# A change to a kernel

A Trainium2 kernel in raw Bass. Each change is traced through the code before it is run; then its result is given, and at the end why.

## The inputs

The reference program's inputs, by name, type and shape:

~~~text
L0_attn_hidden_states: float32 [4, 1024, 256]
L0_attn_in_proj_w: float32 [4, 1024, 256]
L0_attn_conv_w: float32 [4, 512, 4]
L0_attn_conv_b: float32 [4, 512]
L0_attn_x_proj_w: float32 [4, 48, 512]
L0_attn_dt_proj_w: float32 [4, 512, 16]
L0_attn_dt_proj_b: float32 [4, 512]
L0_attn_A_log: float32 [4, 512, 16]
L0_attn_D_param: float32 [4, 512]
L0_attn_out_proj_w: float32 [4, 256, 512]
L0_attn_norm_w: float32 [4, 256]
L0_attn_norm_f_w: float32 [256]
L0_ffn_w1_w: float32 [1024, 256]
L0_ffn_w1_s: float32 [1024]
L0_ffn_w2_w: float32 [1024, 256]
L0_ffn_w2_s: float32 [1024]
L0_ffn_h1_w: float32 [1024, 1024]
L0_ffn_h1_s: float32 [1024]
L0_ffn_h2_w: float32 [1024, 1024]
L0_ffn_h2_s: float32 [1024]
L0_ffn_w3_w: float32 [256, 1024]
L0_ffn_w3_s: float32 [256]
~~~

## The kernel

This version passes the check below. Parts that the changes do not touch are left out, as marked.

~~~python
from contextlib import ExitStack
import concourse.bass as bass
from concourse import mybir
ALU = mybir.AluOpType
ACT = mybir.ActivationFunctionType
F32 = mybir.dt.float32
P = 128
BATCH, LENGTH, DIM = 4, 1024, 256
LAYERS, STATES, TAPS = 4, 16, 4
INNER = 2 * DIM
RANK = DIM // 16
HIDDEN = 1024
EPS = 1e-5
TOK = 512
NT = TOK // P
DC = DIM // P
EC = INNER // P
HC = HIDDEN // P
HALVES = LENGTH // TOK
GROUP = 4
NG = STATES // GROUP
STEPS = NG * EC
XD = RANK + 2 * STATES
PAIR = 2
ROUNDS = BATCH * LAYERS
PER_PAIR = PAIR * LAYERS
SLOTS = ROUNDS + (BATCH // PAIR) * PAIR
V_NORM = 0
V_CONV = V_NORM + DC
V_CBIAS = V_CONV + EC * TAPS
V_DTBIAS = V_CBIAS + EC
V_SKIP = V_DTBIAS + EC
V_ALL = V_SKIP + EC
def past(count):
    return not isinstance(count, int) or count > 0
def slot_of(rnd):
    return rnd + PAIR * (rnd // PER_PAIR)
def layer_of(rnd):
    return (rnd % PER_PAIR) // PAIR
def rows(slot, half):
    return bass.ds(slot * LENGTH + half * TOK, TOK)
def tokens_view(dram_rows):
    return dram_rows.rearrange("(t p) d -> p t d", p=P)
# ... lines 44 to 48 left out
def normalise_input(nc, x, residual):
    units = BATCH * HALVES
    with ExitStack() as ctx:
        def sb(name, shape):
            return ctx.enter_context(nc.sbuf_tensor(name, shape, F32))
        def sem(name):
            return ctx.enter_context(nc.semaphore(name))
# ... lines 56 to 59 left out
        var = [sb(f"pre_var{h}", [P, NT]) for h in range(2)]
        root = [sb(f"pre_root{h}", [P, NT]) for h in range(2)]
        rstd = [sb(f"pre_rstd{h}", [P, NT]) for h in range(2)]
        loaded = [sem(f"pre_loaded{h}") for h in range(2)]
# ... lines 64 to 66 left out
        var_done = sem("pre_var_done")
        root_done = sem("pre_root_done")
        rstd_done = sem("pre_rstd_done")
        y_done = sem("pre_y_done")
        block = ctx.enter_context(nc.Block())
        @block.sync
        def _(sp):
            for u in range(units):
                h = u % 2
                if u >= 2:
                    sp.wait_ge(y_done, NT * (u - 1))
                sp.dma_start(xin[h][:], tokens_view(x[bass.ds(u * TOK, TOK), :])).then_inc(loaded[h], 16)
        @block.gpsimd
        def _(pool):
            for u in range(units):
                h = u % 2
                seq, half = u // HALVES, u % HALVES
                slot = slot_of(PER_PAIR * (seq // PAIR) + seq % PAIR)
                pool.wait_ge(y_done, NT * (u + 1))
                pool.dma_start(tokens_view(residual[rows(slot, half), :]), yout[h][:]).then_inc(stored[h], 16)
            for h in range(2):
                pool.wait_ge(stored[h], 16 * (units // 2))
        @block.scalar
        def _(act):
            for u in range(units):
                h = u % 2
                act.wait_ge(var_done, u + 1)
                act.activation(root[h][:], var[h][:], ACT.Sqrt).then_inc(root_done, 1)
        @block.vector
        def _(dve):
            for u in range(units):
                h = u % 2
                dve.wait_ge(loaded[h], 16 * (u // 2 + 1))
                for t in range(NT):
                    dve.bn_stats(stats[h][:, t, :], xin[h][:, t, :]).then_inc(stats_done, 1)
# ... lines 102 to 105 left out
                if u >= 2:
                    dve.wait_ge(root_done, u - 1)
                dve.tensor_scalar(var[h][:], moments[h][:, :, 1], EPS, None, ALU.add).then_inc(var_done, 1)
                dve.wait_ge(root_done, u + 1)
                dve.reciprocal(rstd[h][:], root[h][:]).then_inc(rstd_done, 1)
                dve.wait_ge(rstd_done, u + 1)
                if u >= 2:
                    dve.wait_ge(stored[h], 16 * (u // 2))
                for t in range(NT):
                    dve.tensor_scalar(yout[h][:, t, :], xin[h][:, t, :], moments[h][:, t, 0:1],
                                      rstd[h][:, t:t + 1], ALU.subtract, ALU.mult).then_inc(y_done, 1)
def mamba_layers(nc, residual, w_in, w_x, w_dt, w_out, vectors, a_log):
    with ExitStack() as ctx:
        def sb(name, shape):
            return ctx.enter_context(nc.sbuf_tensor(name, shape, F32))
        def sem(name):
            return ctx.enter_context(nc.semaphore(name))
# ... lines 123 to 156 left out
        ysum = [ctx.enter_context(nc.psum_tensor(f"ysum{c}", [P, TOK], F32)) for c in range(EC)]
        pq = [ctx.enter_context(nc.psum_tensor(f"pq{i}", [P, TOK], F32)) for i in range(2)]
        pp = [ctx.enter_context(nc.psum_tensor(f"pp{i}", [P, TOK], F32)) for i in range(2)]
# ... lines 160 to 171 left out
        scan_done, hlast_saved, hc_made = sem("scan_done"), sem("hlast_saved"), sem("hc_made")
# ... lines 173 to 177 left out
        block = ctx.enter_context(nc.Block())
# ... lines 179 to 209 left out
            def store(j, h):
                w = 2 * j + h
                sp.wait_ge(r_made, 2 * (w + 1))
                sp.dma_start(tokens_view(residual[rows(slot_of(j) + PAIR, h), :]), r_c[:]).then_inc(r_stored, 16)
            def stage(j, h, first=False, last=False):
                u = 2 * j + h
                if not first:
                    load_rc(j + h - 1, 1 - h)
                if not last:
                    load_ra(j + h, 1 - h)
                if h == 1 and not last:
                    load_alog(j + 1)
                if not first:
                    store(j + h - 1, 1 - h)
                if h == 0:
                    if not first:
                        sp.wait_ge(out_full, 2 * u)
                    sp.dma_start(wout[:], w_out[layer_of(j)].rearrange("(c p) d -> p c d", p=P)).then_inc(wout_loaded, 16)
                    if not isinstance(j, int) or j + 1 < ROUNDS:
                        load_prep_weights(j + 1)
# ... lines 230 to 713 left out
        def _(pool):
            def normalise(j, h):
                v = 2 * j + h
                pool.wait_ge(sq_made, NT * (v + 1))
                if past(v):
                    pool.wait_ge(hn_made, v)
                pool.tensor_tensor(msq[:], sq[:], per_dim[:], ALU.mult).then_inc(rs_made, 1)
                pool.wait_ge(rs_made, 3 * v + 1)
                pool.tensor_tensor(msq[:], msq[:], eps[:], ALU.add).then_inc(rs_made, 1)
                pool.wait_ge(rs_made, 3 * v + 2)
                pool.tensor_tensor(rs[:], msq[:], neg_half[:], ALU.pow).then_inc(rs_made, 1)
                pool.wait_ge(rs_made, 3 * v + 3)
                pool.tensor_tensor(r_a[:], r_a[:], rs[:].rearrange("p (t a) -> p t a", a=1).to_broadcast([P, NT, DIM]),
                                   ALU.mult).then_inc(hn_made, 1)
# ... lines 728 to 737 left out
            def inject(u, h, k):
# ... lines 739 to 745 left out
                pool.tensor_tensor(hx[c][:], dtu[h][:, c:c + 1, :].to_broadcast([P, GROUP, TOK]), b_all[g % 2][:],
                                   ALU.mult).then_inc(inject_made, 1)
            def stage(j, h, first=False, last=False):
                u = 2 * j + h
                jv, hv = j + h, 1 - h
                for k in range(STEPS):
                    inject(u, h, k)
                    if not last:
                        if k == 2:
                            normalise(jv, hv)
                        if k == 3:
                            lead(jv, hv)
            make_identity(pool, ident, ident_made)
            for tile, value in ((neg_half, -0.5), (eps, EPS), (per_dim, 1.0 / DIM), (zeros, 0.0)):
                pool.memset(tile[:], value).then_inc(ident_made, 1)
            pool.wait_ge(ident_made, 6)
            normalise(0, 0)
# ... lines 763 to 770 left out
def feed_forward(nc, x, residual, norm_f, w1, w2, h1, h2, w3, scales, w3_scale, out):
    units = BATCH * HALVES
    LN_ATT, LN_IN, LN_OUT = range(3)
    GATE, UP, MID1, MID2 = range(4)
    with ExitStack() as ctx:
        def sb(name, shape):
            return ctx.enter_context(nc.sbuf_tensor(name, shape, F32))
        def psum(name):
            return ctx.enter_context(nc.psum_tensor(name, [P, TOK], F32))
        def sem(name):
            return ctx.enter_context(nc.semaphore(name))
# ... lines 782 to 784 left out
        w1_sb = sb("w1_sb", [P, DC, HIDDEN])
        w2_sb = sb("w2_sb", [P, DC, HIDDEN])
        h1_sb = sb("h1_sb", [P, HC, HIDDEN])
        h2_sb = sb("h2_sb", [P, HC, HIDDEN])
        w3_sb = sb("w3_sb", [P, HC, DIM])
        sc_sb = sb("sc_sb", [P, 4, HC])
# ... lines 791 to 797 left out
        yT = sb("f_yT", [P, DC, TOK])
        ha = sb("f_ha", [P, HC, TOK])
        hb = sb("f_hb", [P, HC, TOK])
        hc = sb("f_hc", [P, HC, TOK])
# ... lines 802 to 807 left out
        var = [sb(f"f_var{i}", [P, NT]) for i in range(3)]
        rstd = [sb(f"f_rstd{i}", [P, NT]) for i in range(3)]
        pm = [psum(f"pm{i}") for i in range(4)]
        pt = [psum(f"pt{i}") for i in range(2)]
        po = [psum(f"po{i}") for i in range(2)]
        made = sem("f_made")
        w12_loaded, h1_loaded, h2_loaded, w3_loaded = (sem(f"f_{n}_loaded") for n in ("w12", "h1", "h2", "w3"))
        small_loaded = sem("f_small_loaded")
# ... lines 816 to 823 left out
        yT_full, yT_made = sem("f_yT_full"), sem("f_yT_made")
        gate_full, up_full, mid1_full, mid2_full = (sem(f"f_{n}_full") for n in ("gate", "up", "mid1", "mid2"))
        silu_made, ha_made, hb_made, hc_made = (sem(f"f_{n}_made") for n in ("silu", "ha", "hb", "hc"))
        o_full, o_scaled, o_normed, o_made = (sem(f"f_{n}") for n in ("o_full", "o_scaled", "o_normed", "o_made"))
        block = ctx.enter_context(nc.Block())
        def res_rows(u):
# ... lines 830 to 833 left out
        def _(sp):
            def load(u):
                if past(u):
                    sp.wait_ge(x1_made, u)
                sp.dma_start(r_in[:], tokens_view(residual[res_rows(u), :])).then_inc(r_loaded, 16)
                sp.dma_start(x_in[:], tokens_view(x[bass.ds(u * TOK, TOK), :])).then_inc(x_loaded, 16)
            def store(u):
                sp.wait_ge(o_made, u + 1)
                sp.dma_start(tokens_view(out[bass.ds(u * TOK, TOK), :]), o_sb[:]).then_inc(out_stored, 16)
            load(0)
            sp.dma_start(w1_sb[:], w1.rearrange("(c p) o -> p c o", p=P)).then_inc(w12_loaded, 16)
            sp.dma_start(w2_sb[:], w2.rearrange("(c p) o -> p c o", p=P)).then_inc(w12_loaded, 16)
            sp.dma_start(h1_sb[:], h1.rearrange("(c p) o -> p c o", p=P)).then_inc(h1_loaded, 16)
            sp.dma_start(h2_sb[:], h2.rearrange("(c p) o -> p c o", p=P)).then_inc(h2_loaded, 16)
            sp.dma_start(w3_sb[:], w3.rearrange("(c p) o -> p c o", p=P)).then_inc(w3_loaded, 16)
# ... lines 849 to 853 left out
            store(units - 1)
            sp.wait_ge(out_stored, 16 * units)
        @block.tensor
        def _(pe):
            def transposes(u):
                pe.wait_ge(y_made, NT * (u + 1))
                if past(u):
                    pe.wait_ge(yT_made, DC * u)
                for c in range(DC):
                    for t in range(NT):
                        i = pe.transpose(pt[c][:, t * P:(t + 1) * P], y[:, t, c * P:(c + 1) * P], ident[:])
                    i.then_inc(yT_full, 1)
            def gated_layers(u):
                pe.wait_ge(yT_made, DC * (u + 1))
                pe.wait_ge(w12_loaded, 32)
                for o in range(HC):
                    gate, up = pm[2 * o % 4], pm[(2 * o + 1) % 4]
                    if o >= 2:
                        pe.wait_ge(ha_made, HC * u + o - 2 + 1)
                    elif past(u):
                        pe.wait_ge(hc_made, HC * u)
                    for w_sb, tile, full in ((w1_sb, gate, gate_full), (w2_sb, up, up_full)):
                        for k in range(DC):
                            i = pe.matmul(tile[:], w_sb[:, k, o * P:(o + 1) * P], yT[:, k, :],
                                          start=(k == 0), stop=(k == DC - 1))
                        i.then_inc(full, 1)
            def middle_layer(u, w_sb, loaded, src, src_made, out_taken, full):
                pe.wait_ge(src_made, HC * (u + 1))
                pe.wait_ge(loaded, 16)
                for o in range(HC):
                    if o >= 4:
                        pe.wait_ge(out_taken, HC * u + o - 4 + 1)
                    for k in range(HC):
                        i = pe.matmul(pm[o % 4][:], w_sb[:, k, o * P:(o + 1) * P], src[:, k, :],
                                      start=(k == 0), stop=(k == HC - 1))
                    i.then_inc(full, 1)
            def last_layer(u):
                pe.wait_ge(hc_made, HC * (u + 1))
                pe.wait_ge(w3_loaded, 16)
                if past(u):
                    pe.wait_ge(o_scaled, 2 * u)
                for half in range(2):
                    for t in range(2):
                        tok = (2 * half + t) * P
                        for k in range(HC):
                            i = pe.matmul(po[half][:, t * DIM:(t + 1) * DIM], hc[:, k, tok:tok + P], w3_sb[:, k, :],
                                          start=(k == 0), stop=(k == HC - 1))
                    i.then_inc(o_full, 1)
            def unit(u, last=False):
                gated_layers(u)
                middle_layer(u, h1_sb, h1_loaded, ha, ha_made, hb_made, mid1_full)
                if not last:
                    transposes(u + 1)
                middle_layer(u, h2_sb, h2_loaded, hb, hb_made, hc_made, mid2_full)
                last_layer(u)
            pe.wait_ge(made, 2)
            transposes(0)
            with pe.Fori(0, units - 1) as u:
                unit(u)
            unit(units - 1, last=True)
        @block.scalar
        def _(act):
            def squares(u):
                act.wait_ge(r_loaded, 16 * (u + 1))
                if past(u):
                    act.wait_ge(yT_full, DC * u)
                    act.wait_ge(msq_made, 2 * u)
                for t in range(NT):
                    act.activation(y[:, t, :], r_in[:, t, :], ACT.Square,
                                   accum_out=sq[:, t:t + 1]).then_inc(sq_made, 1)
            def take_yT(u):
                if past(u):
                    act.wait_ge(up_full, HC * u)
                for c in range(DC):
                    act.wait_ge(yT_full, DC * u + c + 1)
                    act.activation(yT[:, c, :], pt[c][:], ACT.Copy).then_inc(yT_made, 1)
            def unit(u, last=False):
                if past(u):
                    act.wait_ge(mid1_full, HC * u)
                for o in range(HC):
                    act.wait_ge(gate_full, HC * u + o + 1)
                    act.activation(ha[:, o, :], pm[2 * o % 4][:], ACT.Silu,
                                   scale=sc_sb[:, GATE, o:o + 1]).then_inc(silu_made, 1)
                if not last:
                    squares(u + 1)
                if past(u):
                    act.wait_ge(mid2_full, HC * u)
                for o in range(HC):
                    act.wait_ge(mid1_full, HC * u + o + 1)
                    act.activation(hb[:, o, :], pm[o % 4][:], ACT.Gelu,
                                   scale=sc_sb[:, MID1, o:o + 1]).then_inc(hb_made, 1)
                if not last:
                    take_yT(u + 1)
                if past(u):
                    act.wait_ge(o_full, 2 * u)
                for o in range(HC):
                    act.wait_ge(mid2_full, HC * u + o + 1)
                    act.activation(hc[:, o, :], pm[o % 4][:], ACT.Gelu,
                                   scale=sc_sb[:, MID2, o:o + 1]).then_inc(hc_made, 1)
            act.dma_start(nf_sb[:], norm_f.rearrange("(a d) -> a d", a=1).to_broadcast([P, DIM])).then_inc(small_loaded, 16)
            act.dma_start(s3_sb[:], w3_scale.rearrange("(a d) -> a d", a=1).to_broadcast([P, DIM])).then_inc(small_loaded, 16)
            act.dma_start(sc_sb[:], scales).then_inc(small_loaded, 16)
            squares(0)
            take_yT(0)
            act.wait_ge(small_loaded, 48)
            with act.Fori(0, units - 1) as u:
                unit(u)
            unit(units - 1, last=True)
        @block.vector
        def _(dve):
            def moments(u, which, src):
                for t in range(NT):
                    dve.bn_stats(stats[which][:, t, :], src[:, t, :]).then_inc(stats_made[which], 1)
                dve.wait_ge(stats_made[which], NT * (u + 1))
                dve.tensor_copy(spare[:], s3_sb[:, 0:1])
                for t in range(NT):
                    dve.bn_aggr(mom[which][:, t, :], stats[which][:, t, :]).then_inc(mom_made[which], 1)
                dve.wait_ge(mom_made[which], NT * (u + 1))
                dve.tensor_scalar(var[which][:], mom[which][:, :, 1], EPS, None, ALU.add).then_inc(var_made[which], 1)
            def normalise(u, which, src, dst, done):
                dve.wait_ge(rstd_made[which], u + 1)
                for t in range(NT):
                    dve.tensor_scalar(dst[:, t, :], src[:, t, :], mom[which][:, t, 0:1], rstd[which][:, t:t + 1],
                                      ALU.subtract, ALU.mult).then_inc(done, 1)
            def prepare(u):
                dve.wait_ge(rms_made, u + 1)
                for t in range(NT):
                    dve.scalar_tensor_tensor(out=r_in[:, t, :], in0=r_in[:, t, :], scalar=rms[:, t:t + 1],
                                             in1=nf_sb[:], op0=ALU.mult, op1=ALU.mult).then_inc(att_scaled, 1)
                dve.wait_ge(att_scaled, NT * (u + 1))
                moments(u, LN_ATT, r_in)
                normalise(u, LN_ATT, r_in, r_in, att_normed)
                dve.wait_ge(att_normed, NT * (u + 1))
                dve.wait_ge(x_loaded, 16 * (u + 1))
                dve.tensor_tensor(x1_next[:], x_in[:], r_in[:], ALU.add).then_inc(x1_made, 1)
                dve.wait_ge(x1_made, u + 1)
                moments(u, LN_IN, x1_next)
                normalise(u, LN_IN, x1_next, y, y_made)
            def gated(u):
                for o in range(HC):
                    dve.wait_ge(silu_made, HC * u + o + 1)
                    dve.wait_ge(up_full, HC * u + o + 1)
                    dve.scalar_tensor_tensor(out=ha[:, o, :], in0=pm[(2 * o + 1) % 4][:],
                                             scalar=sc_sb[:, UP, o:o + 1], in1=ha[:, o, :],
                                             op0=ALU.mult, op1=ALU.mult).then_inc(ha_made, 1)
            def close(u):
                if past(u):
                    dve.wait_ge(out_stored, 16 * u)
                for half in range(2):
                    dve.wait_ge(o_full, 2 * u + half + 1)
                    dve.tensor_tensor(o_sb[:, 2 * half:2 * half + 2, :],
                                      po[half][:].rearrange("p (t d) -> p t d", d=DIM),
                                      s3_sb[:].rearrange("p (a d) -> p a d", a=1).to_broadcast([P, 2, DIM]),
                                      ALU.mult).then_inc(o_scaled, 1)
                dve.wait_ge(o_scaled, 2 * (u + 1))
                moments(u, LN_OUT, o_sb)
                normalise(u, LN_OUT, o_sb, o_sb, o_normed)
                dve.wait_ge(o_normed, NT * (u + 1))
                dve.tensor_tensor(o_sb[:], o_sb[:], x1[:], ALU.add).then_inc(o_made, 1)
            def move_x1(u):
                if past(u):
                    dve.wait_ge(o_made, u)
                dve.tensor_copy(x1[:], x1_next[:]).then_inc(x1_moved, 1)
                dve.wait_ge(x1_moved, u + 1)
            def unit(u, first=False, last=False):
                gated(u)
                if not first:
                    close(u - 1)
                move_x1(u)
                if not last:
                    prepare(u + 1)
            dve.wait_ge(small_loaded, 48)
            prepare(0)
            unit(0, first=True)
            with dve.Fori(1, units - 1) as u:
                unit(u)
            unit(units - 1, last=True)
            close(units - 1)
        @block.gpsimd
        def _(pool):
            def root(u, which):
                pool.wait_ge(var_made[which], u + 1)
                pool.tensor_tensor(rstd[which][:], var[which][:], neg_half[:], ALU.pow).then_inc(rstd_made[which], 1)
            def root_mean_square(u):
                pool.wait_ge(sq_made, NT * (u + 1))
                if past(u):
                    pool.wait_ge(rms_made, u)
                    pool.wait_ge(att_scaled, NT * u)
                pool.tensor_tensor(msq[:], sq[:], per_dim[:], ALU.mult).then_inc(msq_made, 1)
                pool.wait_ge(msq_made, 2 * u + 1)
                pool.tensor_tensor(msq[:], msq[:], eps[:], ALU.add).then_inc(msq_made, 1)
                pool.wait_ge(msq_made, 2 * u + 2)
                pool.tensor_tensor(rms[:], msq[:], neg_half[:], ALU.pow).then_inc(rms_made, 1)
            def unit(u, first=False, last=False):
                if not first:
                    root(u - 1, LN_OUT)
                if not last:
                    root_mean_square(u + 1)
                    root(u + 1, LN_ATT)
                    root(u + 1, LN_IN)
            make_identity(pool, ident, made)
            for tile, value in ((neg_half, -0.5), (eps, EPS), (per_dim, 1.0 / DIM)):
                pool.memset(tile[:], value).then_inc(made, 1)
            pool.wait_ge(made, 5)
            root_mean_square(0)
# ... lines 1059 to 1065 left out
def build(nc, x, w_in, w_x, w_dt, w_out, vectors, a_log, norm_f, w1, w2, h1, h2, w3, scales, w3_scale, out):
    residual = nc.dram_tensor("residual", [SLOTS * LENGTH, DIM], F32).ap()
    normalise_input(nc, x, residual)
    mamba_layers(nc, residual, w_in, w_x, w_dt, w_out, vectors, a_log)
    feed_forward(nc, x, residual, norm_f, w1, w2, h1, h2, w3, scales, w3_scale, out)
# ... lines 1071 to 1073 left out
def kernel(**inputs):
# ... lines 1075 to 1094 left out
    aps = {k: nc.dram_tensor(f"{k}_dram", v.shape, F32, kind="ExternalInput").ap() for k, v in arrays.items()}
    out = nc.dram_tensor("out_dram", (BATCH * LENGTH, DIM), F32, kind="ExternalOutput").ap()
# ... lines 1097 to 1100 left out
~~~

## The check

Each version is built for the chip and then run in the instruction-level simulator with its race detector on. The run must end, and the outputs must be finite and agree with the reference within bounds. A version can fail by a data race, a semaphore race, a deadlock, NaN or inf, wrong values, a read of memory that it has not written, or a refusal by the build. The simulator fills memory that was never written with NaN and refuses most reads of bytes that still belong to an earlier tile.

## Change 1, to the kernel above

~~~diff
--- before.py
+++ after.py
@@ -4,6 +4,8 @@
 ALU = mybir.AluOpType
 ACT = mybir.ActivationFunctionType
 F32 = mybir.dt.float32
+F32R = mybir.dt.float32r
+I32 = mybir.dt.int32
 P = 128
 BATCH, LENGTH, DIM = 4, 1024, 256
 LAYERS, STATES, TAPS = 4, 16, 4
@@ -46,8 +48,15 @@
     pool.wait_ge(made, 1)
     pool.affine_select(out=ident[:], in_=ident[:], compare_op=ALU.not_equal, fill=1.0, base=0,
                        pattern=[[-1, P]], channel_multiplier=1).then_inc(made, 1)
-def normalise_input(nc, x, residual):
+def normalise_input(nc, x, residual, weights, exact):
     units = BATCH * HALVES
+    cols = DC * HIDDEN
+    chunks = []
+    for w in weights:
+        rows_of_chunk = cols * P // w.shape[1]
+        chunks += [w[r:r + rows_of_chunk, :].rearrange("(c p) o -> p c o", p=P)
+                   for r in range(0, w.shape[0], rows_of_chunk)]
+    RING = 3
     with ExitStack() as ctx:
         def sb(name, shape):
             return ctx.enter_context(nc.sbuf_tensor(name, shape, F32))
@@ -60,6 +69,13 @@
         var = [sb(f"pre_var{h}", [P, NT]) for h in range(2)]
         root = [sb(f"pre_root{h}", [P, NT]) for h in range(2)]
         rstd = [sb(f"pre_rstd{h}", [P, NT]) for h in range(2)]
+        wt = [sb(f"pre_wt{i}", [P, cols]) for i in range(RING)]
+        rounded = [ctx.enter_context(nc.sbuf_tensor(f"pre_rounded{i}", [P, cols], F32R)) for i in range(2)]
+        lost = sb("pre_lost", [P, len(chunks)])
+        lost_sum = sb("pre_lost_sum", [P, 1])
+        ones = sb("pre_ones", [P, 1])
+        exact_sb = ctx.enter_context(nc.sbuf_tensor("pre_exact", [1, 1], I32))
+        lost_all = ctx.enter_context(nc.psum_tensor("pre_lost_all", [P, TOK], F32))
         loaded = [sem(f"pre_loaded{h}") for h in range(2)]
         stored = [sem(f"pre_stored{h}") for h in range(2)]
         stats_done = sem("pre_stats_done")
@@ -68,6 +84,10 @@
         root_done = sem("pre_root_done")
         rstd_done = sem("pre_rstd_done")
         y_done = sem("pre_y_done")
+        wt_loaded = [sem(f"pre_wt_loaded{i}") for i in range(RING)]
+        rounded_made, diff_made, lost_made = sem("pre_rounded_made"), sem("pre_diff_made"), sem("pre_lost_made")
+        ones_made, lost_all_made = sem("pre_ones_made"), sem("pre_lost_all_made")
+        exact_made, exact_stored = sem("pre_exact_made"), sem("pre_exact_stored")
         block = ctx.enter_context(nc.Block())
         @block.sync
         def _(sp):
@@ -76,24 +96,64 @@
                 if u >= 2:
                     sp.wait_ge(y_done, NT * (u - 1))
                 sp.dma_start(xin[h][:], tokens_view(x[bass.ds(u * TOK, TOK), :])).then_inc(loaded[h], 16)
+            sp.wait_ge(exact_made, 1)
+            sp.dma_start(exact, exact_sb[:]).then_inc(exact_stored, 16)
+            sp.wait_ge(exact_stored, 16)
+        @block.tensor
+        def _(pe):
+            pe.wait_ge(ones_made, 1)
+            pe.wait_ge(lost_made, len(chunks) + 1)
+            pe.matmul(lost_all[0:1, 0:1], lost_sum[:], ones[:], start=True, stop=True).then_inc(lost_all_made, 1)
         @block.gpsimd
         def _(pool):
-            for u in range(units):
+            def differ(i):
+                pool.wait_ge(rounded_made, i + 1)
+                pool.tensor_tensor(wt[i % RING][:], wt[i % RING][:], rounded[i % 2][:],
+                                   ALU.subtract).then_inc(diff_made, 1)
+            def store(u):
                 h = u % 2
                 seq, half = u // HALVES, u % HALVES
                 slot = slot_of(PER_PAIR * (seq // PAIR) + seq % PAIR)
                 pool.wait_ge(y_done, NT * (u + 1))
                 pool.dma_start(tokens_view(residual[rows(slot, half), :]), yout[h][:]).then_inc(stored[h], 16)
+            for i in range(len(chunks)):
+                if 2 <= i < units + 2:
+                    store(i - 2)
+                differ(i)
             for h in range(2):
                 pool.wait_ge(stored[h], 16 * (units // 2))
         @block.scalar
         def _(act):
-            for u in range(units):
-                h = u % 2
-                act.wait_ge(var_done, u + 1)
-                act.activation(root[h][:], var[h][:], ACT.Sqrt).then_inc(root_done, 1)
+            def load_chunk(i):
+                if i >= RING:
+                    act.wait_ge(lost_made, i - RING + 1)
+                act.dma_start(wt[i % RING][:].rearrange("p (c o) -> p c o", o=chunks[i].shape[2]),
+                              chunks[i]).then_inc(wt_loaded[i % RING], 16)
+            def add_up(i):
+                act.wait_ge(diff_made, i + 1)
+                act.activation(wt[i % RING][:], wt[i % RING][:], ACT.Abs,
+                               accum_out=lost[:, i:i + 1]).then_inc(lost_made, 1)
+            for i in range(RING):
+                load_chunk(i)
+            for i in range(len(chunks)):
+                if i < units:
+                    h = i % 2
+                    act.wait_ge(var_done, i + 1)
+                    act.activation(root[h][:], var[h][:], ACT.Sqrt).then_inc(root_done, 1)
+                act.wait_ge(wt_loaded[i % RING], 16 * (i // RING + 1))
+                if i >= 2:
+                    act.wait_ge(diff_made, i - 1)
+                act.activation(rounded[i % 2][:], wt[i % RING][:], ACT.Copy).then_inc(rounded_made, 1)
+                if i >= 1:
+                    add_up(i - 1)
+                    if i - 1 + RING < len(chunks):
+                        load_chunk(i - 1 + RING)
+            add_up(len(chunks) - 1)
+            act.wait_ge(lost_made, len(chunks))
+            act.activation(lost[:], lost[:], ACT.Copy, accum_out=lost_sum[:]).then_inc(lost_made, 1)
         @block.vector
         def _(dve):
+            dve.memset(ones[:], 1.0).then_inc(ones_made, 1)
             for u in range(units):
                 h = u % 2
                 dve.wait_ge(loaded[h], 16 * (u // 2 + 1))
@@ -114,6 +174,8 @@
                 for t in range(NT):
                     dve.tensor_scalar(yout[h][:, t, :], xin[h][:, t, :], moments[h][:, t, 0:1],
                                       rstd[h][:, t:t + 1], ALU.subtract, ALU.mult).then_inc(y_done, 1)
+            dve.wait_ge(lost_all_made, 1)
+            dve.tensor_scalar(exact_sb[:], lost_all[0:1, 0:1], 0.0, None, ALU.is_equal).then_inc(exact_made, 1)
 def mamba_layers(nc, residual, w_in, w_x, w_dt, w_out, vectors, a_log):
     with ExitStack() as ctx:
         def sb(name, shape):
@@ -768,7 +830,7 @@
                 stage(j, 1)
             stage(ROUNDS - 1, 0)
             stage(ROUNDS - 1, 1, last=True)
-def feed_forward(nc, x, residual, norm_f, w1, w2, h1, h2, w3, scales, w3_scale, out):
+def feed_forward(nc, x, residual, exact, norm_f, w1, w2, h1, h2, w3, scales, w3_scale, out):
     units = BATCH * HALVES
     LN_ATT, LN_IN, LN_OUT = range(3)
     GATE, UP, MID1, MID2 = range(4)
@@ -782,11 +844,6 @@
         ident = sb("f_ident", [P, P])
         neg_half, eps, per_dim = sb("f_neg_half", [P, NT]), sb("f_eps", [P, NT]), sb("f_per_dim", [P, NT])
         spare = sb("f_spare", [P, 1])
-        w1_sb = sb("w1_sb", [P, DC, HIDDEN])
-        w2_sb = sb("w2_sb", [P, DC, HIDDEN])
-        h1_sb = sb("h1_sb", [P, HC, HIDDEN])
-        h2_sb = sb("h2_sb", [P, HC, HIDDEN])
-        w3_sb = sb("w3_sb", [P, HC, DIM])
         sc_sb = sb("sc_sb", [P, 4, HC])
         s3_sb = sb("s3_sb", [P, DIM])
         nf_sb = sb("nf_sb", [P, DIM])
@@ -795,10 +852,17 @@
         x1_next = sb("f_x1_next", [P, NT, DIM])
         x1 = sb("f_x1", [P, NT, DIM])
         y = sb("f_y", [P, NT, DIM])
-        yT = sb("f_yT", [P, DC, TOK])
-        ha = sb("f_ha", [P, HC, TOK])
-        hb = sb("f_hb", [P, HC, TOK])
-        hc = sb("f_hc", [P, HC, TOK])
+        raw = [sb(f"f_raw{i}", [P, TOK]) for i in range(4)]
+        def operands(split):
+            n, dtype, kind = (2, F32R, "split") if split else (1, F32, "whole")
+            with ExitStack() as place:
+                def tile(name, shape):
+                    return place.enter_context(nc.sbuf_tensor(f"f_{name}_{kind}", shape, dtype))
+                weights = (tile("w1", [P, DC, HIDDEN]), tile("w2", [P, DC, HIDDEN]), tile("h1", [P, HC, HIDDEN]),
+                           tile("h2", [P, HC, HIDDEN]), tile("w3", [P, HC, DIM]))
+                yT, ha, hb = tile("yT", [P, n, DC, TOK]), tile("ha", [P, n, HC, TOK]), tile("hb", [P, n, HC, TOK])
+            return weights, yT, (ha, hb, ha)
+        exact_sb = ctx.enter_context(nc.sbuf_tensor("f_exact_sb", [1, 1], I32))
         o_sb = sb("f_o", [P, NT, DIM])
         sq = sb("f_sq", [P, NT])
         msq = sb("f_msq", [P, NT])
@@ -807,6 +871,7 @@
         mom = [sb(f"f_mom{i}", [P, NT, 2]) for i in range(3)]
         var = [sb(f"f_var{i}", [P, NT]) for i in range(3)]
         rstd = [sb(f"f_rstd{i}", [P, NT]) for i in range(3)]
+        by_program = {split: operands(split) for split in (True, False)}
         pm = [psum(f"pm{i}") for i in range(4)]
         pt = [psum(f"pt{i}") for i in range(2)]
         po = [psum(f"po{i}") for i in range(2)]
@@ -822,10 +887,26 @@
         att_scaled, att_normed, x1_made, y_made = (sem(f"f_{n}") for n in ("att_scaled", "att_normed", "x1_made", "y_made"))
         x1_moved = sem("f_x1_moved")
         yT_full, yT_made = sem("f_yT_full"), sem("f_yT_made")
+        exact_loaded, yT_low_made = sem("f_exact_loaded"), sem("f_yT_low_made")
         gate_full, up_full, mid1_full, mid2_full = (sem(f"f_{n}_full") for n in ("gate", "up", "mid1", "mid2"))
-        silu_made, ha_made, hb_made, hc_made = (sem(f"f_{n}_made") for n in ("silu", "ha", "hb", "hc"))
+        silu_made = sem("f_silu_made")
+        chunk_made = [sem(f"f_chunk_made{i}") for i in range(3)]
+        high_made = [sem(f"f_high_made{i}") for i in range(3)]
+        low_made = [sem(f"f_low_made{i}") for i in range(3)]
         o_full, o_scaled, o_normed, o_made = (sem(f"f_{n}") for n in ("o_full", "o_scaled", "o_normed", "o_made"))
         block = ctx.enter_context(nc.Block())
+        def parts(split):
+            return range(2 if split else 1)
+        def chunk(layer, o, split):
+            hidden = by_program[split][2]
+            return raw[o % 4][:] if split else hidden[layer][:, 0, o, :]
+        def choose(engine, program):
+            engine.wait_ge(exact_loaded, 16)
+            flag = engine.value_load(exact_sb[0:1, 0:1])
+            with engine.If(flag == 1):
+                program(True)
+            with engine.Else():
+                program(False)
         def res_rows(u):
             seq = u // HALVES
             pair = seq // PAIR
@@ -840,12 +921,8 @@
             def store(u):
                 sp.wait_ge(o_made, u + 1)
                 sp.dma_start(tokens_view(out[bass.ds(u * TOK, TOK), :]), o_sb[:]).then_inc(out_stored, 16)
+            sp.dma_start(exact_sb[:], exact).then_inc(exact_loaded, 16)
             load(0)
-            sp.dma_start(w1_sb[:], w1.rearrange("(c p) o -> p c o", p=P)).then_inc(w12_loaded, 16)
-            sp.dma_start(w2_sb[:], w2.rearrange("(c p) o -> p c o", p=P)).then_inc(w12_loaded, 16)
-            sp.dma_start(h1_sb[:], h1.rearrange("(c p) o -> p c o", p=P)).then_inc(h1_loaded, 16)
-            sp.dma_start(h2_sb[:], h2.rearrange("(c p) o -> p c o", p=P)).then_inc(h2_loaded, 16)
-            sp.dma_start(w3_sb[:], w3.rearrange("(c p) o -> p c o", p=P)).then_inc(w3_loaded, 16)
             load(1)
             with sp.Fori(0, units - 2) as u:
                 load(u + 2)
@@ -855,40 +932,60 @@
             sp.wait_ge(out_stored, 16 * units)
         @block.tensor
         def _(pe):
-            def transposes(u):
+            def transposes(u, split):
                 pe.wait_ge(y_made, NT * (u + 1))
                 if past(u):
                     pe.wait_ge(yT_made, DC * u)
+                    if split:
+                        pe.wait_ge(yT_low_made, DC * u)
                 for c in range(DC):
                     for t in range(NT):
                         i = pe.transpose(pt[c][:, t * P:(t + 1) * P], y[:, t, c * P:(c + 1) * P], ident[:])
                     i.then_inc(yT_full, 1)
-            def gated_layers(u):
+            def await_chunk(u, layer, k, split):
+                if split:
+                    pe.wait_ge(high_made[layer], HC * u + k + 1)
+                    pe.wait_ge(low_made[layer], HC * u + k + 1)
+                else:
+                    pe.wait_ge(chunk_made[layer], HC * u + k + 1)
+            def gated_layers(u, split):
+                (w1_sb, w2_sb, *_), yT, _ = by_program[split]
                 pe.wait_ge(yT_made, DC * (u + 1))
+                if split:
+                    pe.wait_ge(yT_low_made, DC * (u + 1))
                 pe.wait_ge(w12_loaded, 32)
                 for o in range(HC):
                     gate, up = pm[2 * o % 4], pm[(2 * o + 1) % 4]
                     if o >= 2:
-                        pe.wait_ge(ha_made, HC * u + o - 2 + 1)
+                        pe.wait_ge(chunk_made[0], HC * u + o - 2 + 1)
                     elif past(u):
-                        pe.wait_ge(hc_made, HC * u)
+                        pe.wait_ge(chunk_made[2], HC * u)
                     for w_sb, tile, full in ((w1_sb, gate, gate_full), (w2_sb, up, up_full)):
                         for k in range(DC):
-                            i = pe.matmul(tile[:], w_sb[:, k, o * P:(o + 1) * P], yT[:, k, :],
-                                          start=(k == 0), stop=(k == DC - 1))
+                            for part in parts(split):
+                                i = pe.matmul(tile[:], w_sb[:, k, o * P:(o + 1) * P],
+                                              yT[:, part, k, :], start=(k == 0 and part == 0),
+                                              stop=(k == DC - 1 and part == parts(split)[-1]))
                         i.then_inc(full, 1)
-            def middle_layer(u, w_sb, loaded, src, src_made, out_taken, full):
-                pe.wait_ge(src_made, HC * (u + 1))
+            def middle_layer(u, w_sb, loaded, layer, full, split):
+                hidden = by_program[split][2]
+                before = layer - 1
                 pe.wait_ge(loaded, 16)
+                pe.wait_ge(chunk_made[before], HC * u + (7 if before == 0 else 5))
                 for o in range(HC):
                     if o >= 4:
-                        pe.wait_ge(out_taken, HC * u + o - 4 + 1)
+                        pe.wait_ge(chunk_made[layer], HC * u + o - 4 + 1)
                     for k in range(HC):
-                        i = pe.matmul(pm[o % 4][:], w_sb[:, k, o * P:(o + 1) * P], src[:, k, :],
-                                      start=(k == 0), stop=(k == HC - 1))
+                        if o == 0:
+                            await_chunk(u, before, k, split)
+                        for part in parts(split):
+                            i = pe.matmul(pm[o % 4][:], w_sb[:, k, o * P:(o + 1) * P],
+                                          hidden[before][:, part, k, :],
+                                          start=(k == 0 and part == 0),
+                                          stop=(k == HC - 1 and part == parts(split)[-1]))
                     i.then_inc(full, 1)
-            def last_layer(u):
-                pe.wait_ge(hc_made, HC * (u + 1))
+            def last_layer(u, split):
+                (*_, w3_sb), _, hidden = by_program[split]
                 pe.wait_ge(w3_loaded, 16)
                 if past(u):
                     pe.wait_ge(o_scaled, 2 * u)
@@ -896,21 +993,29 @@
                     for t in range(2):
                         tok = (2 * half + t) * P
                         for k in range(HC):
-                            i = pe.matmul(po[half][:, t * DIM:(t + 1) * DIM], hc[:, k, tok:tok + P], w3_sb[:, k, :],
-                                          start=(k == 0), stop=(k == HC - 1))
+                            if half == 0 and t == 0:
+                                await_chunk(u, 2, k, split)
+                            for part in parts(split):
+                                i = pe.matmul(po[half][:, t * DIM:(t + 1) * DIM],
+                                              hidden[2][:, part, k, tok:tok + P],
+                                              w3_sb[:, k, :], start=(k == 0 and part == 0),
+                                              stop=(k == HC - 1 and part == parts(split)[-1]))
                     i.then_inc(o_full, 1)
-            def unit(u, last=False):
-                gated_layers(u)
-                middle_layer(u, h1_sb, h1_loaded, ha, ha_made, hb_made, mid1_full)
-                if not last:
-                    transposes(u + 1)
-                middle_layer(u, h2_sb, h2_loaded, hb, hb_made, hc_made, mid2_full)
-                last_layer(u)
+            def program(split):
+                h1_sb, h2_sb = by_program[split][0][2:4]
+                def unit(u, last=False):
+                    gated_layers(u, split)
+                    middle_layer(u, h1_sb, h1_loaded, 1, mid1_full, split)
+                    middle_layer(u, h2_sb, h2_loaded, 2, mid2_full, split)
+                    if not last:
+                        transposes(u + 1, split)
+                    last_layer(u, split)
+                transposes(0, split)
+                with pe.Fori(0, units - 1) as u:
+                    unit(u)
+                unit(units - 1, last=True)
             pe.wait_ge(made, 2)
-            transposes(0)
-            with pe.Fori(0, units - 1) as u:
-                unit(u)
-            unit(units - 1, last=True)
+            choose(pe, program)
         @block.scalar
         def _(act):
             def squares(u):
@@ -921,44 +1026,65 @@
                 for t in range(NT):
                     act.activation(y[:, t, :], r_in[:, t, :], ACT.Square,
                                    accum_out=sq[:, t:t + 1]).then_inc(sq_made, 1)
-            def take_yT(u):
+            def take_yT(u, split):
+                yT = by_program[split][1]
                 if past(u):
                     act.wait_ge(up_full, HC * u)
                 for c in range(DC):
                     act.wait_ge(yT_full, DC * u + c + 1)
-                    act.activation(yT[:, c, :], pt[c][:], ACT.Copy).then_inc(yT_made, 1)
-            def unit(u, last=False):
-                if past(u):
-                    act.wait_ge(mid1_full, HC * u)
+                    act.activation(yT[:, 0, c, :], pt[c][:], ACT.Copy).then_inc(yT_made, 1)
+            def await_raw(u, layer, o):
+                if o >= 4:
+                    act.wait_ge(low_made[layer], HC * u + o - 4 + 1)
+                elif layer > 0:
+                    act.wait_ge(low_made[layer - 1], HC * u + o + 4 + 1)
+                elif past(u):
+                    act.wait_ge(low_made[2], HC * (u - 1) + o + 4 + 1)
+            def high(u, layer, o):
+                hidden = by_program[True][2]
+                act.wait_ge(chunk_made[layer], HC * u + o + 1)
+                act.activation(hidden[layer][:, 0, o, :], raw[o % 4][:],
+                               ACT.Copy).then_inc(high_made[layer], 1)
+            def layer_outputs(u, layer, split):
+                full = (gate_full, mid1_full, mid2_full)[layer]
+                func = ACT.Silu if layer == 0 else ACT.Gelu
+                scales = (GATE, MID1, MID2)[layer]
                 for o in range(HC):
-                    act.wait_ge(gate_full, HC * u + o + 1)
-                    act.activation(ha[:, o, :], pm[2 * o % 4][:], ACT.Silu,
-                                   scale=sc_sb[:, GATE, o:o + 1]).then_inc(silu_made, 1)
-                if not last:
-                    squares(u + 1)
-                if past(u):
-                    act.wait_ge(mid2_full, HC * u)
-                for o in range(HC):
-                    act.wait_ge(mid1_full, HC * u + o + 1)
-                    act.activation(hb[:, o, :], pm[o % 4][:], ACT.Gelu,
-                                   scale=sc_sb[:, MID1, o:o + 1]).then_inc(hb_made, 1)
-                if not last:
-                    take_yT(u + 1)
-                if past(u):
-                    act.wait_ge(o_full, 2 * u)
-                for o in range(HC):
-                    act.wait_ge(mid2_full, HC * u + o + 1)
-                    act.activation(hc[:, o, :], pm[o % 4][:], ACT.Gelu,
-                                   scale=sc_sb[:, MID2, o:o + 1]).then_inc(hc_made, 1)
+                    if split:
+                        await_raw(u, layer, o)
+                    act.wait_ge(full, HC * u + o + 1)
+                    tile = pm[2 * o % 4] if layer == 0 else pm[o % 4]
+                    act.activation(chunk(layer, o, split), tile[:], func, scale=sc_sb[:, scales, o:o + 1]).then_inc(
+                        silu_made if layer == 0 else chunk_made[layer], 1)
+                    if split and o >= 1:
+                        high(u, layer, o - 1)
+                if split:
+                    high(u, layer, HC - 1)
+            def program(split):
+                def unit(u, last=False):
+                    if past(u):
+                        act.wait_ge(o_full, 2 * u)
+                    layer_outputs(u, 0, split)
+                    if not last:
+                        squares(u + 1)
+                    if past(u):
+                        act.wait_ge(mid2_full, HC * u)
+                    layer_outputs(u, 1, split)
+                    act.wait_ge(mid1_full, HC * (u + 1))
+                    layer_outputs(u, 2, split)
+                    if not last:
+                        take_yT(u + 1, split)
+                take_yT(0, split)
+                act.wait_ge(small_loaded, 48)
+                unit(0)
+                with act.Fori(1, units - 1) as u:
+                    unit(u)
+                unit(units - 1, last=True)
             act.dma_start(nf_sb[:], norm_f.rearrange("(a d) -> a d", a=1).to_broadcast([P, DIM])).then_inc(small_loaded, 16)
             act.dma_start(s3_sb[:], w3_scale.rearrange("(a d) -> a d", a=1).to_broadcast([P, DIM])).then_inc(small_loaded, 16)
             act.dma_start(sc_sb[:], scales).then_inc(small_loaded, 16)
             squares(0)
-            take_yT(0)
-            act.wait_ge(small_loaded, 48)
-            with act.Fori(0, units - 1) as u:
-                unit(u)
-            unit(units - 1, last=True)
+            choose(act, program)
         @block.vector
         def _(dve):
             def moments(u, which, src):
@@ -975,28 +1101,45 @@
                 for t in range(NT):
                     dve.tensor_scalar(dst[:, t, :], src[:, t, :], mom[which][:, t, 0:1], rstd[which][:, t:t + 1],
                                       ALU.subtract, ALU.mult).then_inc(done, 1)
-            def prepare(u):
+            def scale_att(u):
                 dve.wait_ge(rms_made, u + 1)
                 for t in range(NT):
                     dve.scalar_tensor_tensor(out=r_in[:, t, :], in0=r_in[:, t, :], scalar=rms[:, t:t + 1],
                                              in1=nf_sb[:], op0=ALU.mult, op1=ALU.mult).then_inc(att_scaled, 1)
                 dve.wait_ge(att_scaled, NT * (u + 1))
                 moments(u, LN_ATT, r_in)
+            def make_x1(u):
                 normalise(u, LN_ATT, r_in, r_in, att_normed)
                 dve.wait_ge(att_normed, NT * (u + 1))
                 dve.wait_ge(x_loaded, 16 * (u + 1))
                 dve.tensor_tensor(x1_next[:], x_in[:], r_in[:], ALU.add).then_inc(x1_made, 1)
                 dve.wait_ge(x1_made, u + 1)
                 moments(u, LN_IN, x1_next)
+            def make_y(u):
                 normalise(u, LN_IN, x1_next, y, y_made)
-            def gated(u):
+            def yT_low(u):
+                yT = by_program[True][1]
+                for c in range(DC):
+                    dve.wait_ge(yT_made, DC * u + c + 1)
+                    dve.tensor_tensor(yT[:, 1, c, :], pt[c][:], yT[:, 0, c, :],
+                                      ALU.subtract).then_inc(yT_low_made, 1)
+            def low(u, layer, o):
+                hidden = by_program[True][2]
+                dve.wait_ge(high_made[layer], HC * u + o + 1)
+                dve.tensor_tensor(hidden[layer][:, 1, o, :], raw[o % 4][:],
+                                  hidden[layer][:, 0, o, :], ALU.subtract).then_inc(low_made[layer], 1)
+            def gated(u, split):
                 for o in range(HC):
                     dve.wait_ge(silu_made, HC * u + o + 1)
                     dve.wait_ge(up_full, HC * u + o + 1)
-                    dve.scalar_tensor_tensor(out=ha[:, o, :], in0=pm[(2 * o + 1) % 4][:],
-                                             scalar=sc_sb[:, UP, o:o + 1], in1=ha[:, o, :],
-                                             op0=ALU.mult, op1=ALU.mult).then_inc(ha_made, 1)
-            def close(u):
+                    tile = chunk(0, o, split)
+                    dve.scalar_tensor_tensor(out=tile, in0=pm[(2 * o + 1) % 4][:], scalar=sc_sb[:, UP, o:o + 1],
+                                             in1=tile, op0=ALU.mult, op1=ALU.mult).then_inc(chunk_made[0], 1)
+                    if split and o >= 1:
+                        low(u, 0, o - 1)
+                if split:
+                    low(u, 0, HC - 1)
+            def scale_out(u):
                 if past(u):
                     dve.wait_ge(out_stored, 16 * u)
                 for half in range(2):
@@ -1007,6 +1150,7 @@
                                       ALU.mult).then_inc(o_scaled, 1)
                 dve.wait_ge(o_scaled, 2 * (u + 1))
                 moments(u, LN_OUT, o_sb)
+            def add_out(u):
                 normalise(u, LN_OUT, o_sb, o_sb, o_normed)
                 dve.wait_ge(o_normed, NT * (u + 1))
                 dve.tensor_tensor(o_sb[:], o_sb[:], x1[:], ALU.add).then_inc(o_made, 1)
@@ -1015,22 +1159,50 @@
                     dve.wait_ge(o_made, u)
                 dve.tensor_copy(x1[:], x1_next[:]).then_inc(x1_moved, 1)
                 dve.wait_ge(x1_moved, u + 1)
-            def unit(u, first=False, last=False):
-                gated(u)
-                if not first:
-                    close(u - 1)
-                move_x1(u)
-                if not last:
-                    prepare(u + 1)
+            def program(split):
+                def unit(u, first=False, last=False):
+                    gated(u, split)
+                    for o in range(HC):
+                        if o == 0 and not first:
+                            scale_out(u - 1)
+                        if o == 1:
+                            if not first:
+                                add_out(u - 1)
+                            move_x1(u)
+                        if not last:
+                            if o == 3:
+                                scale_att(u + 1)
+                            if o == 5:
+                                make_x1(u + 1)
+                            if o == 7:
+                                make_y(u + 1)
+                        if split:
+                            low(u, 1, o)
+                    if split:
+                        for o in range(HC):
+                            low(u, 2, o)
+                        if not last:
+                            yT_low(u + 1)
+                if split:
+                    yT_low(0)
+                unit(0, first=True)
+                with dve.Fori(1, units - 1) as u:
+                    unit(u)
+                unit(units - 1, last=True)
             dve.wait_ge(small_loaded, 48)
-            prepare(0)
-            unit(0, first=True)
-            with dve.Fori(1, units - 1) as u:
-                unit(u)
-            unit(units - 1, last=True)
-            close(units - 1)
+            scale_att(0)
+            make_x1(0)
+            make_y(0)
+            choose(dve, program)
+            scale_out(units - 1)
+            add_out(units - 1)
         @block.gpsimd
         def _(pool):
+            def load_weights(split):
+                loads = zip((w1, w2, h1, h2, w3), by_program[split][0],
+                            (w12_loaded, w12_loaded, h1_loaded, h2_loaded, w3_loaded))
+                for dram, tile, loaded in loads:
+                    pool.dma_start(tile[:], dram.rearrange("(c p) o -> p c o", p=P)).then_inc(loaded, 16)
             def root(u, which):
                 pool.wait_ge(var_made[which], u + 1)
                 pool.tensor_tensor(rstd[which][:], var[which][:], neg_half[:], ALU.pow).then_inc(rstd_made[which], 1)
@@ -1054,6 +1226,7 @@
             make_identity(pool, ident, made)
             for tile, value in ((neg_half, -0.5), (eps, EPS), (per_dim, 1.0 / DIM)):
                 pool.memset(tile[:], value).then_inc(made, 1)
+            choose(pool, load_weights)
             pool.wait_ge(made, 5)
             root_mean_square(0)
             root(0, LN_ATT)
@@ -1065,9 +1238,10 @@
             root(units - 1, LN_OUT)
 def build(nc, x, w_in, w_x, w_dt, w_out, vectors, a_log, norm_f, w1, w2, h1, h2, w3, scales, w3_scale, out):
     residual = nc.dram_tensor("residual", [SLOTS * LENGTH, DIM], F32).ap()
-    normalise_input(nc, x, residual)
+    exact = nc.dram_tensor("exact", [1, 1], I32).ap()
+    normalise_input(nc, x, residual, (w1, w2, h1, h2, w3), exact)
     mamba_layers(nc, residual, w_in, w_x, w_dt, w_out, vectors, a_log)
-    feed_forward(nc, x, residual, norm_f, w1, w2, h1, h2, w3, scales, w3_scale, out)
+    feed_forward(nc, x, residual, exact, norm_f, w1, w2, h1, h2, w3, scales, w3_scale, out)
 def by_partition(np, a):
     layers, channels = a.shape[:2]
     return a.reshape(layers, channels // P, P, -1).transpose(0, 2, 1, 3).reshape(layers, P, -1)
~~~

### Trace

1. The diff in order.
 - Header: F32R and I32.
 - `normalise_input`: takes weights and `exact`; adds `wt[3]`, `rounded[2]`, `lost`, `lost_sum`, `ones`, `exact_sb`, PSUM `lost_all` and new semaphores. SP stores the flag, PE has one matmul, pool gets `differ`, ACT gets chunk loads, copies and Abs sums, DVE makes the flag.
 - `feed_forward` storage: resident weights and yT/ha/hb/hc become `by_program` tiles in two kinds, plus `raw[4]`. `ha_made`, `hb_made`, `hc_made` become `chunk_made[3]`, `high_made[3]`, `low_made[3]`.
 - SP: loses the weight loads, gains the flag load.
 - PE, ACT, DVE: programs in two branches with reordered units. Pool: loads weights.
 - `build`: DRAM `exact`.

2. Chunks: `cols = 2*1024 = 2048`, so a chunk has 262144 elements. w1 and w2 give 1 each, h1 and h2 give 4 each (256 rows), w3 gives 1 of 1024 rows (c=8, o=256). Total 11; every chunk is 2048 elements per partition. Units are 8, so `2 <= i < units + 2` stores units 0..7 within `range(11)`.

3. Does the ring of three overwrite live bytes? Chunk 3 reuses slot 0 and waits `lost_made >= 1`. `add_up(0)` needs `diff_made >= 1`, and `differ(0)` needs `rounded_made >= 1`, so every earlier reader is done. Last: chunk 10 goes to slot 1 and waits `lost_made >= 8`, which is `add_up(7)`, the previous user of slot 1; its load wait is 16*4 = 64, the fourth load of that slot. `rounded[i % 2]` at i=2 waits `diff_made >= 1`, the reader of chunk 0. Each slot has its own DMA semaphore.

4. Could the three engines lock? Middle trip i=5. ACT waits `var_done >= 6`, so DVE must finish unit 4, which needs `stored[0] >= 32`: units 0 and 2. Pool stores unit 2 at its i=4, before `differ(4)`, after `differ(3)`, which needs only copy 3. Unit 2's `y_done` needs root 2, made at ACT's i=2. No return edge. Last: `add_up(10)` takes `lost_made` to 11, the wait for 11 covers all columns of `lost`, the final Copy makes 12, and PE's `len(chunks) + 1` is 12.

5. Flag: the matmul writes `lost_all[0:1, 0:1]`, DVE reads only that element after `lost_all_made`, and SP stores after `exact_made`, then waits for 16. `feed_forward`'s SP loads it and every chooser waits `exact_loaded >= 16`. Either branch computes the product, so the value only selects a program.

6. Space in `feed_forward`. Split weights: 8192+8192+32768+32768+8192 = 90112 bytes. yT is 8192, ha and hb 32768 each, so split is 163840. `raw` adds 8192. Six token tiles take 24576. With ident 512, s3 and nf 2048, sc 128 and small statistics below 2 KiB, the total is near 200000. The Trainium skill's SBUF page leaves about 208 KiB, 212992 bytes. Fits with over 10 KiB to spare.
 The whole kind lies over the split kind because `place` closes. Can a later tile land there? Only `psum` allocations follow, and one branch runs. The banks are pm 4, pt 2, po 2: eight.

7. Weights into F32R tiles: a F32 source with a float32r destination is a cast, which the DMA page ties to the GpSimd queue. `pool.dma_start` issues them, so the move from SP is what legality needs. Other F32R tiles are written by ACT Copy and DVE subtract; in each matmul both operands share the kind.

8. PSUM hand-over between layers. Layer 0 has o=6 in pm0/pm1 and o=7 in pm2/pm3. The middle layer waits `chunk_made[0] >= 8u+7` before pm0, and its o=0 loop awaits all eight chunks before pm1..3. Layer 1 to 2: pm0 was last o=4, so 8u+5 is right; the k loop then awaits 8. At o=4 it waits `chunk_made[layer] >= 8u+1`, the reader of pm0. The next unit waits `chunk_made[2] >= 8u`. All banks covered.

9. Does `raw` lose a chunk? Layer 0, o=4: `low_made[0] >= 8u+1`, the last reader of raw0. Layer 1, o=0: `low_made[0] >= 8u+5`, which is o=4. Next unit, layer 0, o=3: `low_made[2] >= 8(u-1)+8`. Unit 0 is peeled, so no negative trip. `high` waits `chunk_made`; `low` waits `high_made`.
 Lock check: ACT at o issues Silu o, then `high(o-1)`, waiting for the DVE product o-1; DVE then takes product o, then `low(o-1)`. Each waits only for an earlier step of the other.

10. ha serves as hidden 0 and hidden 2. Does layer 2 overwrite it while PE reads? ACT waits `mid1_full >= 8(u+1)` before layer 2, so all layer-1 matmuls are done. DVE's low half follows `high_made[2]`, hence the same wait. The next unit writes ha after `o_full >= 2u`, when the last layer has read it. hb waits `mid2_full >= 8u`.

11. yT and pt: `take_yT(u+1)` waits `up_full >= 8(u+1)`. `yT_low` reads pt[c] after `yT_made`, so ACT and DVE do not meet in one bank. `transposes` waits for both counts before rewriting pt. PE waits for both before reading yT.

12. Reordered units, u=1. PE: gated, layer 1, layer 2, transposes(2), last. transposes(2) wants `y_made >= 12`, from `make_y(2)` at DVE's o==7, before `low(1,1,7)`. DVE's `scale_att(2)` at o==3 needs `rms_made`, from `squares(2)`, which ACT issues before its layer 1. `scale_out(0)` needs `o_full` 1 and 2, from unit 0. Pool's order, root LN_OUT of 0, then root mean square, ATT and IN of 2, equals DVE's. `move_x1(1)` follows `add_out(0)`, the reader of x1, and precedes `make_x1(2)`, the writer of x1_next. In the unsplit branch the `low` calls vanish and the order holds.

13. SP's loop is partly left out; the printed `load(u)` waits `x1_made >= u`, and `store(u)` waits `o_made >= u+1`. With load(u+2) ahead of store(u), x1 of u+1 is made in DVE unit u and `add_out(u)` comes in unit u+1. No cycle shows. At the end, `scale_out(7)` and `add_out(7)` stand after `choose`, matched by pool's last root.

14. Names: `scales` inside `layer_outputs` is local, so the DMA of `scales` still sees the argument. No removed name (`hc_made`, `ha`, `w1_sb`) remains in the printed lines outside a local binding. Accuracy: weights go to the split program only when the rounding loss is zero, and activations keep a high and a low part.

15. Weighing: no printed line fails. The riskiest new access is layer 2 writing over ha, closed by `act.wait_ge(mid1_full, HC * (u + 1))`. Residual risk is the builder's treatment of tiles used after `place` closes and of `value_load` with `If`, which the Trainium skill does not say. A pass is forecast.

Verdict before the run: it passes the check (chance of passing: 79 in 100).

### Result

The version passed the check.

## Why change 1 passed

A near version deadlocked:

~~~text
DeadlockException: Deadlock detected!
simulate(): machine quiescent with 23 timeline(s) still parked — deadlock:
  core 0 I-143: parked on SemWait { wait: SyncWait { sync_type: semaphore, id: 106, ant_name: Some("pre_var_done"), wait_mode: sem_ge_imm, wait_value: Some(4), wait_reg: None }, receive_overhead_ns: 8 }
  core 0 I-275: parked on SemWait { wait: SyncWait { sync_type: semaphore, id: 102, ant_name: Some("pre_stored0"), wait_mode: sem_ge_imm, wait_value: Some(16), wait_reg: None }, receive_overhead_ns: 7 }
[cut]
~~~

From that version to this one:

~~~diff
--- before.py
+++ after.py
@@ -111,13 +111,14 @@
                 pool.tensor_tensor(wt[i % RING][:], wt[i % RING][:], rounded[i % 2][:],
                                    ALU.subtract).then_inc(diff_made, 1)
-            for i in range(len(chunks) - units):
-                differ(i)
-            for u in range(units):
+            def store(u):
                 h = u % 2
-                differ(len(chunks) - units + u)
                 seq, half = u // HALVES, u % HALVES
                 slot = slot_of(PER_PAIR * (seq // PAIR) + seq % PAIR)
                 pool.wait_ge(y_done, NT * (u + 1))
                 pool.dma_start(tokens_view(residual[rows(slot, half), :]), yout[h][:]).then_inc(stored[h], 16)
+            for i in range(len(chunks)):
+                if 2 <= i < units + 2:
+                    store(i - 2)
+                differ(i)
             for h in range(2):
                 pool.wait_ge(stored[h], 16 * (units // 2))
~~~

The risky place is the input pass, where pool now does both the chunk subtractions and the stores that DVE waits for. Chunk work needs DVE: ACT's copy 3 stands behind `act.wait_ge(var_done, i + 1)` with value 4. DVE in turn needs the stores: unit 2 waits `stored[0] >= 16`, which is unit 0's store. Pool must therefore reach `store(0)` before it waits for copy 3.

The line `if 2 <= i < units + 2:` with `store(i - 2)` ahead of `differ(i)` does that. `store(0)` comes at i=2 and follows only `differ(0)` and `differ(1)`. It needs `y_done >= 4`, which unit 0 reaches without any store.

The near version's pool stream had `differ(0)` to `differ(2)`, then `differ(3)`, and only then the store of unit 0, which it never reached. `differ(3)` waits `rounded_made >= 4`. ACT waits `pre_var_done` 4, DVE waits `pre_stored0` 16, and pool waits for ACT. The message prints the first two waits, I-143 and I-275; the pool wait is likely in the part cut off, but the code forces it. The deciding rule comes from the code: each engine's waits block what follows in its stream, and these three formed a ring.

On a chip. No chip run of this version is shown, and a pass in the simulator leaves that open.

The trace in hindsight. The forecast was right. Step 4 decided it: it put pool's store of unit 2 at i=4, before `differ(4)` and after `differ(3)`, and found no return edge. It ran the middle trip, while the near version locked earlier, with ACT at i=3 and DVE at unit 2. The same lines close both trips. The 11 chunks of step 2, the load count 64 of step 3, the 163840 bytes of step 6 and the 12 of step 12 recount correctly. Step 13 rests partly on SP lines left out, and step 15 named builder behaviour as unknown. The pass settles both for the simulator: the reused tiles, `value_load` and `If` are accepted, and SP's loop does not lock.

To carry over. When a change puts new waiting work on an engine that also issues stores other engines wait for, trace whether each store is reached before any wait whose increment depends, through the other engines, on that store.
